# A change to a kernel

A Trainium2 kernel in Tile for eight cores. Each change is traced through the code before it is run; then its result is given, and at the end why.

## The inputs

From the reference program:

~~~python
kernel_name = 'mk_seq_preln_d1_jaxref_r8_300691'
~~~

The reference program's inputs, by name, type and shape, before any split over the cores:

~~~text
L0_attn_x: bfloat16 [16, 256, 128]
L0_attn_W_qkv: bfloat16 [128, 384]
L0_attn_ln_gamma: bfloat16 [8]
L0_attn_ln_beta: bfloat16 [8]
L0_attn_W_proj: bfloat16 [128, 128]
L0_attn_b_proj: bfloat16 [128]
L0_ffn_Wqkv: bfloat16 [6, 128, 3072]
L0_ffn_q_scale: bfloat16 [6, 64]
L0_ffn_k_scale: bfloat16 [6, 64]
L0_ffn_Wo: bfloat16 [6, 1024, 128]
L0_ffn_ln_g: bfloat16 [6, 128]
L0_ffn_ln_b: bfloat16 [6, 128]
L0_ffn_W1: bfloat16 [6, 128, 682]
L0_ffn_b1: bfloat16 [6, 682]
L0_ffn_W2: bfloat16 [6, 341, 128]
L0_ffn_b2: bfloat16 [6, 128]
~~~

## The kernel

This version passes the check below. Lines that stand in the diff are not repeated here, as marked.

~~~python
import math
import numpy as np
import concourse.tile as tile
from concourse import mybir
BF = mybir.dt.bfloat16
F32 = mybir.dt.float32
A = mybir.AluOpType
F = mybir.ActivationFunctionType
# ... lines 9 to 14 stand in the diff
def input_shard_spec():
    return {"L0_attn_x": (("core_a", "core_b", "hbm"), None, None)}
def _tables():
    half = np.arange(0, 64, 2, dtype=np.float64)
    inv_freq = 1.0 / 10000.0 ** (half / 64)
    t = np.arange(T, dtype=np.float64)
    ang = inv_freq[:, None] * t[None, :]
    base = (half + 0.4 * 64) / (1.4 * 64)
    power = (t - T // 2) / 16
    sc = base[:, None] ** power[None, :]
# ... lines 25 to 31 stand in the diff
    p = np.arange(128)
    ident = np.eye(128)
# ... lines 34 to 46 stand in the diff
    nxt = np.where(a[None, :] <= p[:, None] % 32, 0.0, -1e30)
    m = np.concatenate([own, nxt], 1)
    mask = np.tile(m[:, None, :], (1, 8, 1))
    mask[:, 7, 32:] = -1e30
# ... lines 51 to 58 stand in the diff
        o += v.shape[1]
    return np.concatenate([np.asarray(v, np.float32) for v in parts.values()], 1), off
def _npbf(x):
    import ml_dtypes
    return x.astype(ml_dtypes.bfloat16)
class K:
    def __init__(self, tc, ins, outs):
        self.tc, self.nc, self.ins, self.outs = tc, tc.nc, ins, outs
# ... lines 67 to 156 stand in the diff
        s0 = cp.tile([128, 32], F32, name="s0")
        nc.vector.tensor_reduce(s0[:], src, axis=mybir.AxisListType.X, op=A.add)
# ... lines 159 to 189 stand in the diff
                nc.gpsimd.tensor_tensor(
                    Ws[:, qk, :, h],
                    W[:, qk * 1024 : qk * 1024 + 1024].rearrange("p (g r h d) -> p g r h d", g=4, r=4, h=2)[:, :, :, h],
                    self.qsb[:, qk, l, h].unsqueeze(1).unsqueeze(1).broadcast_to((128, 4, 4, 32)), A.mult)
        b1 = self.lp.tile([128, 6], F32, name=n("b1e"), tag="b1e")
        pb = self.ps()
        for ag in range(2):
# ... lines 197 to 208 stand in the diff
                               reason="act table order")
    def act(self, out, in_, f, **kw):
        i = self.nc.scalar.activation(out, in_, f, **kw)
        if f in (F.Ln, F.Exp, F.Gelu):
            self.dep(i, self.tab)
            self.users.append(i)
        return i
    def table(self, name):
        i = self.nc.scalar.preload_act_table_set(name)
        for u in self.users:
            self.dep(i, u)
        if self.tab is not None:
            self.dep(i, self.tab)
        self.tab, self.users = i, []
    def ln(self, b, xb, out, g=None):
        nc = self.nc
        xc = self.ps()
        nc.tensor.matmul(xc[:, 0:T], self.c["cen"], xb, start=True, stop=True)
        sq = self.w(b, "lnsq", [T])
        self.act(sq[:], xc[:, 0:T], F.Square)
        va = self.ps()
        nc.tensor.matmul(va[:, 0:T], self.c["ones"], sq[:], start=True, stop=True)
        lg = self.w(b, "lnlg", [T], F32)
        self.act(lg[:], va[:, 0:T], F.Ln, bias=1e-5)
# ... lines 233 to 248 stand in the diff
        for t in range(2):
            nc.tensor.transpose(px[:, 128 * t : 128 * t + 128], self.xin[:, 2 * b + t, :], c["ident"])
        xT = self.w(b, "xT", [T], F32)
        nc.vector.tensor_copy(xT[:], px[:, 0:T])
# ... lines 253 to 259 stand in the diff
        qn = []
        for qk in range(2):
            pq = self.ps()
            nc.tensor.matmul(pq[:, 0:T], self.W0c[:, qk].rearrange("p h d -> p (h d)"), z[:], start=True, stop=True)
            sq = self.w(b, f"q0s{qk}", [T])
            self.act(sq[:], pq[:, 0:T], F.Square)
            pv = self.ps()
            nc.tensor.matmul(pv[:, 0:T], c["bd8"], sq[:], start=True, stop=True)
            lg = self.w(b, f"q0l{qk}", [T], F32)
            self.act(lg[:], pv[:, 0:T], F.Ln, bias=1e-5)
            rs = self.w(b, f"q0r{qk}", [T], F32)
            self.act(rs[:], lg[:], F.Exp, scale=-0.5)
            q = self.w(b, f"q0n{qk}", [T])
            nc.vector.scalar_tensor_tensor(q[:], pq[:, 0:T], gam, rs[:], A.mult, A.mult)
            qn.append(q)
        q = self.w(b, "q0f", [T])
        nc.vector.tensor_scalar(q[:], qn[0][:], bet, None, A.add)
        km = self.w(b, "k0m", [4, T])
        hmf = self.hmf
        for cc in range(4):
            nc.vector.tensor_scalar(km[:, cc], qn[1][:], bet, hmf[:, cc : cc + 1], A.add, A.mult)
        Vm = self.Vm[b]
        for w2 in range(2):
            pv = self.ps()
            nc.tensor.matmul(pv[:, 0:128], z[:, 128 * w2 : 128 * w2 + 128], self.W0[:, 256:384], start=True, stop=True)
            for cc in range(4):
                nc.scalar.activation(
                    Vm[:, w2, cc].rearrange("p (R k) -> p R k", R=4)[:, :, 8 * cc : 8 * cc + 8],
                    pv[:, 0:128].rearrange("p (R k) -> p R k", R=4)[:, :, 8 * cc : 8 * cc + 8], F.Copy)
        yield
        P = self.w(b, "P", [4, 4, 2, 64])
        S = [self.ps() for _ in range(4)]
        for cc in range(4):
            for w2 in range(2):
                for u in range(2):
                    for R in range(4):
                        t0 = 128 * w2 + 64 * u
                        nc.tensor.matmul(S[R][64 * u : 64 * u + 64, (cc * 2 + w2) * 64 : (cc * 2 + w2) * 64 + 64],
                                         km[32 * R : 32 * R + 32, cc, t0 : t0 + 64], q[32 * R : 32 * R + 32, t0 : t0 + 64],
                                         start=True, stop=True)
        for R in range(4):
            self.act(P[:, R].rearrange("p a b c -> p (a b c)"), S[R][:], F.Exp)
        yield
        O = [self.ps() for _ in range(2)]
        for od in range(2):
            for w2 in range(2):
                for cc in range(4):
                    for R in range(4):
                        for u in range(2):
                            col = od * 128 + w2 * 64
                            lh = Vm[64 * u : 64 * u + 64, w2, cc, 32 * R : 32 * R + 32] if od == 0 else \
                                c["onesc"][64 * u : 64 * u + 64, 32 * cc : 32 * cc + 32]
                            nc.tensor.matmul(O[u][32 * R : 32 * R + 32, col : col + 64], lh,
                                             P[64 * u : 64 * u + 64, R, cc, w2, :], start=cc == 0, stop=cc == 3)
        On = self.w(b, "O0n", [2, 2, 64])
        for u in range(2):
            lg = self.w(b, f"o0l{u}", [128], F32)
            self.act(lg[:], O[u][:, 128:256], F.Ln)
            rs = self.w(b, f"o0r{u}", [128], F32)
            self.act(rs[:], lg[:], F.Exp, scale=-1.0)
            nc.vector.tensor_tensor(On[:, :, u], O[u][:, 0:128].rearrange("p (w q) -> p w q", w=2),
                                    rs[:].rearrange("p (w q) -> p w q", w=2), A.mult)
        y = self.ps()
        nc.tensor.matmul(y[:, 0:T], self.Wp0[:], On[:].rearrange("p a b c -> p (a b c)"), start=True, stop=True)
        x1 = self.w(b, "x1", [T], F32)
        bp = self.vT[:, self.vi["bp"] : self.vi["bp"] + 1]
# ... lines 326 to 357 stand in the diff
            pv = self.ps()
            for wi in range(2):
                w = 2 * w2 + wi
                for r in range(4):
# ... lines 362 to 438 stand in the diff
                    nc.tensor.matmul(O[r][64 * cc : 64 * cc + 64, j * T + 32 * w : j * T + 32 * w + n],
# ... lines 440 to 495 stand in the diff
        with tc.sbuf_pool(name="cp", bufs=1) as self.cp, tc.sbuf_pool(name="lp", bufs=2) as self.lp, \
                tc.sbuf_pool(name="wp", bufs=1) as self.wp, tc.psum_pool(name="pp", bufs=4) as self.pp:
# ... lines 498 to 515 stand in the diff
                            next(s[b])
# ... lines 517 to 529 stand in the diff
~~~

## The check

Each version is built for the chip and then run in the instruction-level simulator with its race detector on. The run must end, and the outputs must be finite and agree with the reference within bounds. A version can fail by a data race, a semaphore race, a deadlock, NaN or inf, wrong values, a read of memory that it has not written, or a refusal by the build. The simulator fills memory that was never written with NaN and refuses most reads of bytes that still belong to an earlier tile. Tile gives a tile its slot at its first write; tiles of one tag take their slots in the order in which the code first writes them, while other ready work may be reordered; a deadlock over slots is found when the kernel is built.

## Change 1, to the kernel above

~~~diff
--- before.py
+++ after.py
@@ -9,6 +9,7 @@
 LNEXP = "natural_log_exp_and_others"
 GELU = "gelu_and_others"
 DEPTH = 6
+OFFSET = 6
 T = 256
 DI = 341
 CH = ((0, 128), (128, 128), (256, 85))
@@ -25,7 +26,7 @@
     c = np.cos(ang)
     tn = np.sin(ang) / c
     perm = np.arange(T).reshape(2, 4, 32).transpose(0, 2, 1).reshape(-1)
-    ctab = np.stack([c * sc, (c / sc)[:, perm]], 1)
+    ctab = np.stack([c * sc, (c / sc)[:, perm]], 1) * 1024.0
     ctab = np.tile(ctab, (4, 1, 1)).reshape(128, 2 * T)
     tk = tn[:, perm]
     ttab = np.tile(np.stack([tn, -tn, tk, -tk], 1), (4, 1, 1)).reshape(128, 4 * T)
@@ -34,13 +35,12 @@
     cen = np.eye(128) - 1.0 / 128
     ones = np.full((128, 128), 1.0 / 128)
     bd8 = (p[:, None] // 8 == p[None, :] // 8) / 8.0
-    cen8 = np.eye(128) - bd8
     j = np.arange(32)
-    oneh = np.stack([(j[None, :] == qk * 4 + p[:, None] // 32) * 1.0 for qk in range(2)], 1).reshape(128, 64)
-    selb = np.concatenate([(p[:, None] % 32 == qk * 4 + p[None, :] // 32) * 1.0 for qk in range(2)], 1)
+    oneh = (j[None, :] % 4 == p[:, None] // 32) * 1.0
+    selb = np.concatenate([(p[:, None] == 32 * g + p[None, :] // 32) * 1.0 for g in range(4)], 1)
     seld = (p[:, None] // 32 == j[None, :] % 4) * 1.0
     selr = np.concatenate(
-        [((p[:, None] % 32 == r) & ((p[:, None] // 32) % 2 == p[None, :] // 64)) * 1.0 for r in range(4)], 1
+        [(p[:, None] == 64 * (p[None, :] // 64) + 32 * jj + r) * 1.0 for r in range(4) for jj in range(2)], 1
     )
     a = np.arange(32)
     own = np.where(a[None, :] >= p[:, None] % 32, 0.0, -1e30)
@@ -51,8 +51,8 @@
     mask = mask.reshape(128, 512)
     hm = np.stack([((p // 8) % 4 == cc) * 1.0 for cc in range(4)], 1)
     onesc = np.stack([np.tile(((np.arange(32) // 8) == cc) * 1.0, (128, 1)) for cc in range(4)], 1).reshape(128, 128)
-    parts = dict(ident=ident, cen=cen, ones=ones, bd8=bd8, cen8=cen8, oneh=oneh, selb=selb, seld=seld, selr=selr,
-                 mask=mask, hm=hm, onesc=onesc, ctab=ctab, ttab=ttab)
+    parts = dict(ident=ident, cen=cen, ones=ones, bd8=bd8, hm=hm, onesc=onesc, oneh=oneh, selb=selb, seld=seld, selr=selr,
+                 mask=mask, ctab=ctab, ttab=ttab)
     off, o = {}, 0
     for k, v in parts.items():
         off[k] = (o, v.shape[1])
@@ -67,90 +67,65 @@
     def ps(self, shape=(128, 512), dt=F32, tag="ps"):
         self.n = getattr(self, "n", 0) + 1
         return self.pp.tile(list(shape), dt, name=f"ps{self.n}", tag=tag)
-    SHARE = dict(sq="sv", v="sv", rb="rC", On="kr", q0l0="fa", q0l1="fa", q0r0="fb", q0r1="fb", lnlg="fa", lnrs="fb",
-                 sm="fa", dlg="fa", o0l0="fa", o0l1="fa", o0r0="fb", o0r1="fb", lnsq="ba", q0s0="ba", q0s1="ba",
-                 q0n0="bb", q0n1="bb", xb="bc", z="bd", x1b="bc", q0f="bd2", xs="xs", xn="bc", O0n="bd", xo="bc")
+    SHARE = dict(q0l0="fa", q0l1="fa", q0r0="fb", q0r1="fb", lnlg="fa", lnrs="fb", lk="fa", lq="fa", dlg="fa",
+                 o0l0="fa", o0l1="fa", o0r0="fb", o0r1="fb", lnsq="ba", q0s0="ba", q0s1="ba", q0n0="bb", q0n1="bb",
+                 xb="bc", z="bd", x1b="bc", q0f="bd2", xn="bc", O0n="bd", xo="bc", xn0="fb", vk="v", vq="v",
+                 P="sqk", rb="sqq")
+    TWO = ("fa", "fb", "ba", "bb", "bc", "xs", "xf", "v")
     def w(self, b, name, shape, dt=BF):
         self.n = getattr(self, "n", 0) + 1
         tag = self.SHARE.get(name, name)
         return self.wp.tile([128] + list(shape), dt, name=f"{name}_{b}_{self.n}", tag=f"{tag}_{b}",
-                            bufs=2 if tag in ("fa", "fb", "ba", "bb", "xs", "xf") else 1)
+                            bufs=2 if tag in self.TWO else 1)
+    def hp(self, n=200):
+        return self.tc.high_priority(offset=n)
     def setup(self):
         nc, ins = self.nc, self.ins
         cp = self.cp
         tab, off = _tables()
         dt = nc.inline_tensor(_npbf(tab), name="ctables")
         x = ins["L0_attn_x"]
+        g = nc.gpsimd
         self.xin = cp.tile([128, 4, 128], BF, name="xin")
         nc.sync.dma_start(out=self.xin[:], in_=x[:, :, :].rearrange("b (t p) c -> p (b t) c", p=128))
         ct = cp.tile([128, tab.shape[1]], BF, name="ct")
         a0 = off["oneh"][0]
         nc.sync.dma_start(out=ct[:, 0:a0], in_=dt[:, 0:a0])
         self.W0 = cp.tile([128, 384], BF, name="W0")
-        nc.sync.dma_start(out=self.W0[:], in_=ins["L0_attn_W_qkv"][:, :])
-        nc.sync.dma_start(out=ct[:, a0:], in_=dt[:, a0:])
+        nc.scalar.dma_start(out=self.W0[:], in_=ins["L0_attn_W_qkv"][:, :])
+        self.Wp0 = cp.tile([128, 128], BF, name="Wp0")
+        nc.scalar.dma_start(out=self.Wp0[:], in_=ins["L0_attn_W_proj"][:, :])
         self.c = {k: ct[:, o : o + n] for k, (o, n) in off.items()}
-        self.Wp0 = cp.tile([128, 128], BF, name="Wp0")
-        nc.sync.dma_start(out=self.Wp0[:], in_=ins["L0_attn_W_proj"][:, :])
+        self.tabs = (ct, dt, a0)
         vec = cp.tile([96, 128], BF, name="vec")
         nc.vector.memset(vec[:], 0.0)
         self.vi = {}
-        g = nc.gpsimd
         r = 0
+        for nm, key in (("gam", "L0_attn_ln_gamma"), ("bet", "L0_attn_ln_beta")):
+            self.vi[nm] = r
+            g.dma_start(out=vec[r : r + 1, :].rearrange("o (h d) -> o h d", d=8),
+                        in_=ins[key][:].unsqueeze(0).unsqueeze(0).broadcast_to((1, 16, 8)))
+            r += 1
         def put(name, n, src, cols=(0, 128)):
             nonlocal r
             self.vi[name] = r
             g.dma_start(out=vec[r : r + n, cols[0] : cols[1]], in_=src)
             r += n
         put("bp", 1, ins["L0_attn_b_proj"][:].unsqueeze(0))
-        for nm, key in (("gam", "L0_attn_ln_gamma"), ("bet", "L0_attn_ln_beta")):
-            self.vi[nm] = r
-            g.dma_start(out=vec[r : r + 1, :].rearrange("o (h d) -> o h d", d=8),
-                        in_=ins[key][:].unsqueeze(0).unsqueeze(0).broadcast_to((1, 16, 8)))
-            r += 1
+        self.vi["qs"] = r
+        for qk, key in enumerate(("L0_ffn_q_scale", "L0_ffn_k_scale")):
+            g.dma_start(out=vec[r : r + 12, :].rearrange("a (q p) -> a q p", q=4),
+                        in_=ins[key][:, :].rearrange("l (h p) -> (l h) p", h=2).unsqueeze(1).broadcast_to((12, 4, 32)))
+            r += 12
+        qsb = cp.tile([128, 2, 6, 64], BF, name="qsb")
+        for qk, key in enumerate(("L0_ffn_q_scale", "L0_ffn_k_scale")):
+            g.dma_start(out=qsb[:, qk], in_=ins[key][:, :].unsqueeze(0).broadcast_to((128, 6, 64)))
         put("lng", 6, ins["L0_ffn_ln_g"][:, :])
         put("lnb", 6, ins["L0_ffn_ln_b"][:, :])
-        put("b2", 6, ins["L0_ffn_b2"][:, :])
         for ag in range(2):
             for c, (o, n) in enumerate(CH):
                 put(f"b1_{ag}{c}", 6, ins["L0_ffn_b1"][:, ag * DI + o : ag * DI + o + n], (0, n))
-        self.vi["qs"] = r
-        for qk, key in enumerate(("L0_ffn_q_scale", "L0_ffn_k_scale")):
-            for rr in range(4):
-                g.dma_start(out=vec[r : r + 12, 32 * rr : 32 * rr + 32],
-                            in_=ins[key][:, :].rearrange("l (h p) -> (l h) p", h=2))
-            r += 12
-        nv = r
-        qsb = cp.tile([128, 2, 6, 64], BF, name="qsb")
-        for qk, key in enumerate(("L0_ffn_q_scale", "L0_ffn_k_scale")):
-            g.dma_start(out=qsb[:, qk], in_=ins[key][:, :].unsqueeze(0).broadcast_to((128, 6, 64)))
-        pv = self.ps()
-        nc.tensor.matmul(pv[:, 0:nv], vec[0:nv, :], self.c["ident"][0:nv, 0:nv], start=True, stop=True)
-        self.vT = cp.tile([128, nv], F32, name="vT")
-        nc.vector.tensor_copy(self.vT[:], pv[:, 0:nv])
-        self.vTb = cp.tile([128, nv], BF, name="vTb")
-        nc.vector.tensor_copy(self.vTb[:], pv[:, 0:nv])
-        q0 = self.vi["qs"]
-        qv = cp.tile([128, 24], F32, name="qv")
-        t1 = cp.tile([128, 24], F32, name="t1")
-        nc.vector.tensor_tensor(t1[:], self.vT[:, q0 : q0 + 24], self.vT[:, q0 : q0 + 24], A.mult)
-        nc.vector.tensor_scalar(t1[:], t1[:], 1e-24, 2e-12, A.is_lt, A.mult)
-        nc.vector.tensor_tensor(qv[:], self.vT[:, q0 : q0 + 24], t1[:], A.add)
-        nc.vector.tensor_tensor(qv[:], qv[:], qv[:], A.mult)
-        inv = cp.tile([128, 24], F32, name="inv")
-        nc.vector.reciprocal(inv[:], qv[:])
-        self.wsel = cp.tile([128, 2, 12, 32], BF, name="wsel")
-        for qk in range(2):
-            nc.vector.tensor_tensor(
-                self.wsel[:, qk],
-                self.c["oneh"][:, qk * 32 : qk * 32 + 32].unsqueeze(1).broadcast_to((128, 12, 32)),
-                inv[:, qk * 12 : qk * 12 + 12].unsqueeze(2).broadcast_to((128, 12, 32)), A.mult)
-        t2 = cp.tile([128, 768], F32, name="t2")
-        qf = qsb[:].rearrange("p a b c -> p (a b c)")
-        nc.vector.tensor_tensor(t2[:], qf, qf, A.mult)
-        nc.vector.tensor_scalar(t2[:], t2[:], 1e-24, 2e-12, A.is_lt, A.mult)
-        self.qsb = cp.tile([128, 2, 6, 2, 32], BF, name="qsbc")
-        nc.vector.tensor_tensor(self.qsb[:].rearrange("p a b c d -> p (a b c d)"), qf, t2[:], A.add)
+        self.vec, self.nv, self.qraw = vec, r, qsb
         W0c = cp.tile([128, 2, 16, 8], BF, name="W0c")
         self.W0c = W0c
         src = self.W0[:, 0:256].rearrange("p (h d) -> p h d", d=8)
@@ -159,31 +134,77 @@
         nc.vector.tensor_scalar(s0[:], s0[:], 0.125, None, A.mult)
         nc.vector.tensor_tensor(W0c[:].rearrange("p a h d -> p (a h) d"), src,
                                 s0[:].unsqueeze(2).broadcast_to((128, 32, 8)), A.subtract)
-        self.kbd, self.Vm = [], []
+        self.hmf = cp.tile([128, 4], F32, name="hmf")
+        nc.vector.tensor_copy(self.hmf[:], self.c["hm"])
+        self.kbd, self.Vm, self.On, self.hh, self.acc = [], [], [], [], []
         for b in range(2):
             vm = cp.tile([128, 2, 4, 128], BF, name=f"Vm{b}")
-            nc.gpsimd.memset(vm[:], 0.0)
+            g.memset(vm[:].rearrange("p a b c -> p (a b c)").bitcast(F32), 0.0)
             self.Vm.append(vm)
         for b in range(2):
             kb = cp.tile([128, 4, 2, 2, 4, 128], BF, name=f"kbd{b}")
-            nc.gpsimd.memset(kb[:], 0.0)
+            (nc.vector if b == 0 else g).memset(kb[:].rearrange("p a b c d e -> p (a b c d e)").bitcast(F32), 0.0)
             self.kbd.append(kb)
+            on = cp.tile([128, 4, 2, 258], BF, name=f"On{b}")
+            g.memset(on[:, :, :, ::257], 0.0)
+            self.On.append(on)
+            hh = cp.tile([128, 3, 258], BF, name=f"hh{b}")
+            g.memset(hh[:], 0.0)
+            g.memset(hh[64:96, 2, 1:257], 1.0)
+            self.hh.append(hh)
         self.L = {}
+    def setup2(self):
+        nc, cp = self.nc, self.cp
+        nv = self.nv
+        ct, dt, a0 = self.tabs
+        nc.sync.dma_start(out=ct[:, a0:], in_=dt[:, a0:])
+        pv = self.ps()
+        nc.tensor.matmul(pv[:, 0:nv], self.vec[0:nv, :], self.c["ident"][0:nv, 0:nv], start=True, stop=True)
+        self.vT = cp.tile([128, nv], F32, name="vT")
+        nc.vector.tensor_copy(self.vT[:], pv[:, 0:nv])
+        self.vTb = cp.tile([128, nv], BF, name="vTb")
+        nc.vector.tensor_copy(self.vTb[:], pv[:, 0:nv])
+    def setup3(self):
+        nc, cp = self.nc, self.cp
+        q0 = self.vi["qs"]
+        qv = cp.tile([128, 24], F32, name="qv")
+        t1 = cp.tile([128, 24], F32, name="t1")
+        nc.vector.tensor_tensor(t1[:], self.vT[:, q0 : q0 + 24], self.vT[:, q0 : q0 + 24], A.mult)
+        nc.vector.tensor_scalar(t1[:], t1[:], 1e-24, 2e-12, A.is_lt, A.mult)
+        nc.vector.tensor_tensor(qv[:], self.vT[:, q0 : q0 + 24], t1[:], A.add)
+        nc.vector.scalar_tensor_tensor(qv[:], qv[:], 2.0**-20, qv[:], A.mult, A.mult)
+        inv = cp.tile([128, 24], F32, name="inv")
+        nc.vector.reciprocal(inv[:], qv[:])
+        self.wsel = cp.tile([128, 24, 32], BF, name="wsel")
+        nc.vector.tensor_tensor(self.wsel[:], self.c["oneh"].unsqueeze(1).broadcast_to((128, 24, 32)),
+                                inv[:].unsqueeze(2).broadcast_to((128, 24, 32)), A.mult)
+        t2 = cp.tile([128, 768], F32, name="t2")
+        qf = self.qraw[:].rearrange("p a b c -> p (a b c)")
+        nc.gpsimd.tensor_tensor(t2[:], qf, qf, A.mult)
+        nc.gpsimd.tensor_scalar(t2[:], t2[:], 1e-24, 2e-12, A.is_lt, A.mult)
+        self.qsb = cp.tile([128, 2, 6, 2, 32], BF, name="qsbc")
+        nc.gpsimd.tensor_tensor(self.qsb[:].rearrange("p a b c d -> p (a b c d)"), qf, t2[:], A.add)
     def load_layer(self, l):
         nc, ins = self.nc, self.ins
         n = lambda s: f"{s}{l}"
         W = self.lp.tile([128, 3072], BF, name=n("W"), tag="W")
         nc.sync.dma_start(out=W[:], in_=ins["L0_ffn_Wqkv"][l, :, :])
         Wo = self.lp.tile([128, 4, 2, 128], BF, name=n("Wo"), tag="Wo")
-        src = ins["L0_ffn_Wo"][l, :, :].rearrange("(j c r d) n -> c r j d n", j=2, c=2, r=4, d=64)
+        src = ins["L0_ffn_Wo"][l, :, :].rearrange("(c jr d) n -> c d jr n", c=2, jr=8, d=64)
         for c in range(2):
-            for r in range(4):
-                nc.sync.dma_start(out=Wo[64 * c : 64 * c + 64, r], in_=src[c, r].rearrange("j d n -> d j n"))
+            nc.sync.dma_start(out=Wo[64 * c : 64 * c + 64].rearrange("p r j n -> p (r j) n"), in_=src[c])
         W1 = self.lp.tile([128, 2 * DI], BF, name=n("W1"), tag="W1")
         nc.sync.dma_start(out=W1[:], in_=ins["L0_ffn_W1"][l, :, :])
         W2 = self.lp.tile([128, 3, 128], BF, name=n("W2"), tag="W2")
-        for c, (o, k) in enumerate(CH):
-            nc.sync.dma_start(out=W2[0:k, c], in_=ins["L0_ffn_W2"][l, o : o + k, :])
+        nc.sync.dma_start(out=W2[:, 0:2], in_=ins["L0_ffn_W2"][l, 0:256, :].rearrange("(c p) n -> p c n", c=2))
+        nc.sync.dma_start(out=W2[0:85, 2], in_=ins["L0_ffn_W2"][l, 256:341, :])
+        nc.sync.dma_start(out=W2[85:86, 2], in_=ins["L0_ffn_b2"][l : l + 1, :])
+        self.L[l] = dict(W=W, Wo=Wo, W1=W1, W2=W2)
+    def prep_layer(self, l):
+        nc = self.nc
+        n = lambda s: f"{s}{l}"
+        L = self.L[l]
+        W, W1 = L["W"], L["W1"]
         Ws = self.lp.tile([128, 2, 4, 2, 4, 32], BF, name=n("Ws"), tag="Ws")
         for qk in (1, 0):
             for h in range(2):
@@ -197,12 +218,9 @@
             for c, (o, k) in enumerate(CH):
                 nc.tensor.matmul(pb[0:k, ag * 3 + c : ag * 3 + c + 1], W1[:, ag * DI + o : ag * DI + o + k],
                                  self.vTb[:, self.vi["lnb"] + l : self.vi["lnb"] + l + 1], start=True, stop=True)
-        for ag in range(2):
-            for c, (o, k) in enumerate(CH):
-                vi = self.vi[f"b1_{ag}{c}"] + l
-                nc.vector.tensor_tensor(b1[0:k, ag * 3 + c : ag * 3 + c + 1], pb[0:k, ag * 3 + c : ag * 3 + c + 1],
-                                        self.vT[0:k, vi : vi + 1], A.add)
-        self.L[l] = dict(W=W, Wo=Wo, W1=W1, W2=W2, Ws=Ws, b1=b1)
+        vi = self.vi["b1_00"] + l
+        nc.vector.tensor_tensor(b1[:], pb[:, 0:6], self.vT[:, vi : vi + 31 : 6], A.add)
+        L["Ws"], L["b1"] = Ws, b1
     def dep(self, a, b):
         self.tc.add_manual_dep(a.ins, b.ins.name,
                                mybir.DependencyInfo(mybir.DependencyClass.NoSync, mybir.DependencyReason.DATA),
@@ -233,16 +251,9 @@
         rs = self.w(b, "lnrs", [T], F32)
         self.act(rs[:], lg[:], F.Exp, scale=-0.5)
         if g is None:
-            nc.vector.tensor_tensor(out, xc[:, 0:T], rs[:], A.mult)
+            out(xc[:, 0:T], rs[:])
         else:
             nc.vector.scalar_tensor_tensor(out, xc[:, 0:T], g, rs[:], A.mult, A.mult)
-    def shift(self, b, xf):
-        xs = self.w(b, "xs", [T])
-        nc = self.nc
-        nc.vector.tensor_copy(xs[0:64, :], xf[0:64, :])
-        nc.vector.tensor_copy(xs[64:128, 1:T], xf[64:128, 0 : T - 1])
-        nc.vector.memset(xs[64:128, 0:1], 0.0)
-        return xs
     def attn0(self, b):
         nc, c = self.nc, self.c
         px = self.ps(dt=BF, shape=(128, 1024))
@@ -253,7 +264,7 @@
         xb = self.w(b, "xb", [T])
         nc.vector.tensor_copy(xb[:], px[:, 0:T])
         z = self.w(b, "z", [T])
-        self.ln(b, xb[:], z[:])
+        self.ln(b, xb[:], lambda xc, rs: nc.vector.tensor_tensor(z[:], xc, rs, A.mult))
         yield
         gam = self.vT[:, self.vi["gam"] : self.vi["gam"] + 1]
         bet = self.vT[:, self.vi["bet"] : self.vi["bet"] + 1]
@@ -326,32 +337,84 @@
         nc.vector.scalar_tensor_tensor(x1[:], y[:, 0:T], bp, xT[:], A.add, A.add)
         x1b = self.w(b, "x1b", [T])
         nc.vector.scalar_tensor_tensor(x1b[:], y[:, 0:T], bp, xT[:], A.add, A.add)
-        xf = self.w(b, "xf", [T], F32)
-        self.ln(b, x1b[:], xf[:])
-        self.x1[b], self.xf[b] = x1, xf
+        yield
+        xf = self.w(b, "xf", [T + 1], F32)
+        xs = self.w(b, "xs", [T + 1])
+        nc.gpsimd.memset(xf[0:64, T : T + 1], 0.0)
+        nc.gpsimd.memset(xf[64:128, 0:1], 0.0)
+        def skew(xc, rs):
+            nc.vector.tensor_tensor(xf[0:64, 0:T], xc[0:64, :], rs[0:64, :], A.mult)
+            nc.vector.tensor_tensor(xf[64:128, 1 : T + 1], xc[64:128, :], rs[64:128, :], A.mult)
+            nc.vector.tensor_copy(xs[:], xf[:])
+        self.ln(b, x1b[:], skew)
+        self.x1[b], self.xf[b], self.xs[b] = x1, xf, xs
         yield
     def layer(self, b, l):
         nc, c = self.nc, self.c
         L = self.L[l]
-        xs = self.shift(b, self.xf[b])
-        xp = xs[:].rearrange("p (v w a) -> p v a w", v=2, w=4)
-        raw = self.w(b, "raw", [4, 2, 2, T])
-        sq = self.w(b, "sq", [4, 2, 2, T])
-        for g in range(4):
-            for qk in (1, 0):
+        xs = self.xs[b]
+        x0 = xs[:, 0:T]
+        xp = x0.rearrange("p (v w a) -> p v a w", v=2, w=4)
+        raw = [self.w(b, "rawq", [4, 2, T]), self.w(b, "rawk", [4, 2, T])]
+        sq = [self.w(b, "sqq", [4, 2, T]), self.w(b, "sqk", [4, 2, T])]
+        rC = [self.w(b, "rCq", [4, T]), self.w(b, "rCk", [4, T])]
+        rot = [self.w(b, "qr", [4, 2, T]), self.w(b, "kr", [4, 2, T])]
+        def rawp(qk):
+            for g in range(4):
                 pq = self.ps()
                 for h in range(2):
                     o = pq[:, h * T : h * T + T]
                     nc.tensor.matmul(o if qk == 0 else o.rearrange("p (v a w) -> p v a w", v=2, w=4),
-                                     L["Ws"][:, qk, g, h].rearrange("p r d -> p (r d)"), xs[:] if qk == 0 else xp,
+                                     L["Ws"][:, qk, g, h].rearrange("p r d -> p (r d)"), x0 if qk == 0 else xp,
                                      start=True, stop=True)
-                self.act(raw[:, g, qk].rearrange("p h t -> p (h t)"), pq[:], F.Copy)
-            r2 = raw[:, g].rearrange("p a h t -> p (a h t)")
-            s2 = sq[:, g].rearrange("p a h t -> p (a h t)")
-            if g % 2 == 0:
-                nc.gpsimd.tensor_tensor(s2, r2, r2, A.mult)
+                self.act(raw[qk][:, g].rearrange("p h t -> p (h t)"), pq[:], F.Copy)
+                eng = nc.vector if qk == 1 else nc.gpsimd
+                r2 = raw[qk][:, g].rearrange("p h t -> p (h t)")
+                eng.tensor_tensor(sq[qk][:, g].rearrange("p h t -> p (h t)"), r2, r2, A.mult)
+        def rmsp(qk):
+            ss = self.ps()
+            for h in range(2):
+                for g in range(4):
+                    nc.tensor.matmul(ss[32 * g : 32 * g + 32, 0:T], self.wsel[:, qk * 12 + 2 * l + h], sq[qk][:, g, h],
+                                     start=h == 0, stop=h == 1)
+            lg = self.w(b, "lk" if qk else "lq", [T], F32)
+            rr = self.w(b, "rk" if qk else "rq", [T])
+            with self.hp():
+                self.act(lg[:], ss[:, 0:T], F.Ln, bias=1e-30)
+                self.act(rr[:], lg[:], F.Exp, scale=-0.5)
+            for g2 in range(2):
+                pr = self.ps()
+                for gi in range(2):
+                    g = 2 * g2 + gi
+                    nc.tensor.matmul(pr[:, gi * T : gi * T + T], c["selb"][:, 128 * g : 128 * g + 128], rr[:],
+                                     start=True, stop=True)
+                nc.vector.scalar_tensor_tensor(
+                    rC[qk][:, 2 * g2 : 2 * g2 + 2], pr[:].rearrange("p (g t) -> p g t", g=2), 1e12 / 1024,
+                    c["ctab"][:, qk * T : qk * T + T].unsqueeze(1).broadcast_to((128, 2, T)), A.min, A.mult)
+        def rotp(qk, G):
+            gs = slice(2 * G, 2 * G + 2)
+            u = raw[qk]
+            v = self.w(b, "vk" if qk else "vq", [2, 2, T])
+            nc.vector.tensor_tensor(u[:, gs], raw[qk][:, gs], rC[qk][:, gs].unsqueeze(2).broadcast_to((128, 2, 2, T)), A.mult)
+            tt = c["ttab"][:, 2 * T * qk : 2 * T * qk + 2 * T].rearrange("p (h t) -> p h t", h=2)
+            nc.vector.tensor_tensor(v[:, :, ::-1], u[:, gs], tt.unsqueeze(1).broadcast_to((128, 2, 2, T)), A.mult)
+            eng = nc.gpsimd if (qk == 0 and G == 1) else nc.vector
+            if eng is nc.gpsimd:
+                for g in range(2):
+                    eng.tensor_tensor(rot[qk][:, 2 * G + g], u[:, 2 * G + g], v[:, g], A.add)
             else:
-                nc.vector.tensor_tensor(s2, r2, r2, A.mult)
+                eng.tensor_tensor(rot[qk][:, gs], u[:, gs], v[:], A.add)
+            if qk == 1:
+                for r in range(4):
+                    nc.sync.dma_start(
+                        out=self.kbd[b][32 * r : 32 * r + 32, gs, :, :, r].rearrange("p g h w t -> p (g h w) t"),
+                        in_=rot[1][32 * r : 32 * r + 32, gs].rearrange("p g h (w t) -> p (g h w) t", w=2))
+        rawp(1)
+        yield
+        rawp(0)
+        yield
+        rmsp(1)
+        yield
         V = self.w(b, "V", [8, 4, 64])
         Wv = L["W"][:, 2048:3072].rearrange("p (g r d) -> p r g d", g=4, r=4)
         for w2 in range(4):
@@ -362,77 +425,52 @@
                     nc.tensor.matmul(pv[32 * r : 32 * r + 32, wi * 256 : wi * 256 + 256].rearrange("p (g d) -> p g d", g=4),
                                      xs[:, 32 * w : 32 * w + 32], Wv[:, r], start=True, stop=True)
             self.act(V[:, 2 * w2 : 2 * w2 + 2].rearrange("p w g d -> p (w g d)"), pv[:], F.Copy)
-        yield
-        ss = self.ps()
-        for i, (qk, h) in enumerate(((0, 0), (0, 1), (1, 0), (1, 1))):
-            for g in range(4):
-                nc.tensor.matmul(ss[32 * g : 32 * g + 32, 0:T], self.wsel[:, qk, 2 * l + h], sq[:, g, qk, h],
-                                 start=i == 0, stop=i == 3)
-        sm = self.w(b, "sm", [T], F32)
-        nc.vector.tensor_scalar(sm[:], ss[:, 0:T], 1e-24, None, A.max)
-        self.act(sm[:], sm[:], F.Ln, scale=2.0**20)
-        rr = self.w(b, "rr", [T])
-        self.act(rr[:], sm[:], F.Exp, scale=-0.5, bias=self.bias10[:, 0:1])
-        rC = self.w(b, "rC", [4, 2, T])
+        rotp(1, 0)
+        yield
+        rotp(1, 1)
+        rmsp(0)
+        yield
+        rotp(0, 0)
+        yield
+        rotp(0, 1)
+        yield
+        q = rot[0]
+        P = self.w(b, "P", [4, 8, 64])
+        dn = self.ps()
         for g in range(4):
-            pr = self.ps()
-            for qk in range(2):
-                nc.tensor.matmul(pr[:, qk * T : qk * T + T], c["selb"][32 * g : 32 * g + 32, 128 * qk : 128 * qk + 128],
-                                 rr[32 * g : 32 * g + 32, :], start=True, stop=True)
-            nc.vector.tensor_tensor(rC[:, g].rearrange("p a t -> p (a t)"), pr[:], c["ctab"], A.mult)
-        yield
-        u = raw
-        v = self.w(b, "v", [4, 2, 2, T])
-        qk_t = [self.w(b, "qr", [4, 2, T]), self.w(b, "kr", [4, 2, T])]
-        kbd = self.kbd[b]
-        for qk in (1, 0):
-            nc.vector.tensor_tensor(u[:, :, qk], raw[:, :, qk], rC[:, :, qk].unsqueeze(2).broadcast_to((128, 4, 2, T)), A.mult)
-            tt = c["ttab"][:, 2 * T * qk : 2 * T * qk + 2 * T].rearrange("p (h t) -> p h t", h=2).unsqueeze(1).broadcast_to((128, 4, 2, T))
-            nc.vector.tensor_tensor(v[:, :, qk, ::-1], u[:, :, qk], tt, A.mult)
-            eng = nc.vector
-            eng.tensor_tensor(qk_t[qk][:], u[:, :, qk], v[:, :, qk], A.add)
-            if qk == 1:
-                for r in range(4):
-                    nc.sync.dma_start(out=kbd[32 * r : 32 * r + 32, :, :, :, r].rearrange("p g h w t -> p (g h w) t"),
-                                      in_=qk_t[1][32 * r : 32 * r + 32].rearrange("p g h (w t) -> p (g h w) t", w=2))
-        yield
-        q = qk_t[0]
-        P = self.w(b, "P", [4, 8, 64])
-        for g in range(4):
-            S = self.ps()
+            S = self.ps(tag="po")
             nc.tensor.matmul(S[:], c["ident"], c["mask"], start=True, stop=False, skip_group_check=True)
             for w in range(8):
                 n = 64 if w < 7 else 32
                 for h in range(2):
-                    nc.tensor.matmul(S[:, 64 * w : 64 * w + n], kbd[:, g, h, w // 4].rearrange("p r (a w) -> p (r a) w", w=4)[:, :, w % 4],
+                    nc.tensor.matmul(S[:, 64 * w : 64 * w + n],
+                                     self.kbd[b][:, g, h, w // 4].rearrange("p r (a w) -> p (r a) w", w=4)[:, :, w % 4],
                                      q[:, g, h, 32 * w : 32 * w + n], start=False, stop=(w == 7 and h == 1),
                                      skip_group_check=True)
             self.act(P[:, g].rearrange("p w t -> p (w t)"), S[:], F.Exp, scale=8.0)
-        yield
-        dn = self.ps()
-        for g in range(4):
             nc.tensor.matmul(dn[32 * g : 32 * g + 32, 0:T], c["seld"], P[:, g, :, 0:32], start=True, stop=False,
                              skip_group_check=True)
-        for g in range(4):
             nc.tensor.matmul(dn[32 * g : 32 * g + 32, 32:T], c["seld"], P[:, g, 0:7, 32:64], start=False, stop=True,
                              skip_group_check=True)
+            if g == 1:
+                yield
         lg = self.w(b, "dlg", [T], F32)
-        self.act(lg[:], dn[:, 0:T], F.Ln)
         rec = self.w(b, "rec", [T])
-        self.act(rec[:], lg[:], F.Exp, scale=-1.0)
+        with self.hp():
+            self.act(lg[:], dn[:, 0:T], F.Ln)
+            self.act(rec[:], lg[:], F.Exp, scale=-1.0)
+        yield
         rb = self.w(b, "rb", [4, 2, T])
-        for j in range(2):
-            for r2 in range(2):
-                pr = self.ps()
-                for ri in range(2):
-                    r = 2 * r2 + ri
-                    nc.tensor.matmul(pr[:, ri * T : ri * T + T], c["selr"][64 * j : 64 * j + 64, 128 * r : 128 * r + 128],
-                                     rec[64 * j : 64 * j + 64, :], start=True, stop=True)
-                self.act(rb[:, 2 * r2 : 2 * r2 + 2, j], pr[:].rearrange("p (r t) -> p r t", r=2), F.Copy)
-        On = self.w(b, "On", [4, 2, T])
+        for r in range(4):
+            pr = self.ps()
+            for j in range(2):
+                nc.tensor.matmul(pr[:, j * T : j * T + T], c["selr"][:, 128 * (2 * r + j) : 128 * (2 * r + j) + 128],
+                                 rec[:], start=True, stop=True)
+            self.act(rb[:, r], pr[:].rearrange("p (j t) -> p j t", j=2), F.Copy)
+        On = self.On[b]
         O = [self.ps(tag="po") for _ in range(4)]
         for g in range(4):
-            cc, j = g % 2, g // 2
+            cc, j = g // 2, g % 2
             for w in range(8):
                 n = 64 if w < 7 else 32
                 for r in range(4):
@@ -440,56 +478,85 @@
                                      V[32 * r : 32 * r + 32, w, g, :], P[32 * r : 32 * r + 32, g, w, 0:n],
                                      start=w == 0, stop=w == 7, skip_group_check=True)
         for r in range(4):
-            nc.vector.tensor_tensor(On[:, r].rearrange("p j t -> p (j t)"), O[r][:], rb[:, r].rearrange("p j t -> p (j t)"),
-                                    A.mult)
+            nc.vector.tensor_tensor(On[:, r, :, 1 : T + 1], O[r][:].rearrange("p (j t) -> p j t", j=2), rb[:, r], A.mult)
         yield
         y = self.ps()
+        WoV = L["Wo"][:].rearrange("p r j n -> p (r j) n")
         for r in range(4):
             for j in range(2):
-                nc.tensor.matmul(y[:, 0:T], L["Wo"][:, r, j], On[:, r, j], start=(r == 0 and j == 0), stop=(r == 3 and j == 1))
-        xa = self.w(b, "xa", [T], F32)
-        nc.vector.tensor_tensor(xa[:], y[:, 0:T], self.xf[b][:], A.add)
-        xs2 = self.shift(b, xa)
+                for hf in range(2):
+                    nc.tensor.matmul(y[64 * hf : 64 * hf + 64, 0 : T + 1], WoV[:, j * 4 + r, 64 * hf : 64 * hf + 64],
+                                     On[:, r, j, 1 - hf : 258 - hf], start=(r == 0 and j == 0), stop=(r == 3 and j == 1))
+        xs2 = self.w(b, "xs", [T + 1])
+        xa = self.w(b, "xa", [T + 1], F32)
+        with self.hp():
+            nc.vector.tensor_tensor(xs2[:], y[:, 0 : T + 1], self.xf[b][:], A.add)
+        nc.vector.tensor_tensor(xa[:], y[:, 0 : T + 1], self.xf[b][:], A.add)
         xn = self.w(b, "xn", [T])
-        self.ln(b, xs2[:], xn[:], self.vT[:, self.vi["lng"] + l : self.vi["lng"] + l + 1])
+        with self.hp():
+            self.ln(b, xs2[:, 0:T], xn[:], self.vT[:, self.vi["lng"] + l : self.vi["lng"] + l + 1])
+        yield
         ge = self.w(b, "ge", [3, T])
-        hh = self.w(b, "hh", [3, T])
+        hh = self.hh[b]
         pf = []
-        for ci, (o, k) in enumerate(CH):
-            p = self.ps()
-            pf.append(p)
-            for ag in (1, 0):
-                nc.tensor.matmul(p[0:k, ag * T : ag * T + T], L["W1"][:, ag * DI + o : ag * DI + o + k], xn[:],
-                                 start=True, stop=True)
-        for ci, (o, k) in enumerate(CH):
-            if ci == 0:
-                self.table(GELU)
-            self.act(ge[0:k, ci], pf[ci][0:k, T : 2 * T], F.Gelu, bias=L["b1"][0:k, 3 + ci : 4 + ci])
-            nc.vector.scalar_tensor_tensor(hh[0:k, ci], pf[ci][0:k, 0:T], L["b1"][0:k, ci : ci + 1], ge[0:k, ci], A.add, A.mult)
-        self.table(LNEXP)
-        y2 = self.ps()
-        for ci, (o, k) in enumerate(CH):
-            nc.tensor.matmul(y2[:, 0:T], L["W2"][0:k, ci], hh[0:k, ci], start=ci == 0, stop=ci == 2)
-        xf = self.w(b, "xf", [T], F32)
-        vb = self.vi["b2"] + l
-        nc.vector.scalar_tensor_tensor(xf[:], y2[:, 0:T], self.vT[:, vb : vb + 1], xa[:], A.add, A.add)
-        self.xf[b] = xf
+        with self.hp():
+            for ci, (o, k) in enumerate(CH):
+                p = self.ps(tag="po")
+                pf.append(p)
+                for ag in (1, 0):
+                    nc.tensor.matmul(p[0:k, ag * T : ag * T + T], L["W1"][:, ag * DI + o : ag * DI + o + k], xn[:],
+                                     start=True, stop=True)
+            for ci, (o, k) in enumerate(CH):
+                if ci == 0:
+                    self.table(GELU)
+                self.act(ge[0:k, ci], pf[ci][0:k, T : 2 * T], F.Gelu, bias=L["b1"][0:k, 3 + ci : 4 + ci])
+                nc.vector.scalar_tensor_tensor(hh[0:k, ci, 1 : T + 1], pf[ci][0:k, 0:T], L["b1"][0:k, ci : ci + 1],
+                                               ge[0:k, ci], A.add, A.mult)
+            self.table(LNEXP)
+            y2 = self.ps()
+            for ci, (o, k) in enumerate(CH):
+                k2 = 86 if ci == 2 else k
+                for hf in range(2):
+                    nc.tensor.matmul(y2[64 * hf : 64 * hf + 64, 0 : T + 1], L["W2"][0:k2, ci, 64 * hf : 64 * hf + 64],
+                                     hh[0:k2, ci, 1 - hf : 258 - hf], start=ci == 0, stop=ci == 2)
+            xsn = self.w(b, "xs", [T + 1])
+            nc.vector.tensor_tensor(xsn[:], y2[:, 0 : T + 1], xa[:], A.add)
+        xf = self.w(b, "xf", [T + 1], F32)
+        nc.vector.tensor_tensor(xf[:], y2[:, 0 : T + 1], xa[:], A.add)
+        self.xf[b], self.xs[b] = xf, xsn
         yield
     def fin(self, b):
         nc = self.nc
         xo = self.w(b, "xo", [T])
-        nc.vector.tensor_tensor(xo[:], self.xf[b][:], self.x1[b][:], A.add)
+        xf, x1 = self.xf[b], self.x1[b]
+        nc.vector.tensor_tensor(xo[0:64, :], xf[0:64, 0:T], x1[0:64, :], A.add)
+        nc.vector.tensor_tensor(xo[64:128, :], xf[64:128, 1 : T + 1], x1[64:128, :], A.add)
         for t in range(2):
             pt = self.ps(dt=BF, shape=(128, 1024))
             nc.tensor.transpose(pt[:, 0:128], xo[:, t::2], self.c["ident"])
             nc.vector.tensor_copy(self.mine[:, b, t], pt[:, 0:128])
         yield
     def stream(self, b):
-        yield from self.attn0(b)
+        at = self.attn0(b)
+        next(at)
+        if b == 0:
+            self.setup2()
+            self.load_layer(0)
+        yield
+        yield from at
         for l in range(DEPTH):
-            if b == 0:
-                self.load_layer(l)
-            yield from self.layer(b, l)
+            if b == 0 and l == 0:
+                self.setup3()
+                self.prep_layer(0)
+            it = self.layer(b, l)
+            for i, _ in enumerate(it):
+                if b == 1 and l + 1 < DEPTH and i == 1:
+                    self.load_layer(l + 1)
+                if b == 0 and l + 1 < DEPTH and i == 9:
+                    if l + 1 not in self.L:
+                        self.load_layer(l + 1)
+                    self.prep_layer(l + 1)
+                yield
         yield from self.fin(b)
     def run(self):
         tc, nc = self.tc, self.nc
@@ -498,18 +565,14 @@
             self.mine = self.cp.tile([128, 2, 2, 128], BF, name="mine")
             self.tab, self.users = None, []
             self.table(LNEXP)
-            self.bias10 = self.cp.tile([128, 1], F32, name="bias10")
-            nc.vector.memset(self.bias10[:], 10.0 * math.log(2.0))
             self.setup()
-            self.hmf = self.cp.tile([128, 4], F32, name="hmf")
-            nc.vector.tensor_copy(self.hmf[:], self.c["hm"])
-            self.x1, self.xf = [None, None], [None, None]
+            self.x1, self.xf, self.xs = [None, None], [None, None], [None, None]
             s = [self.stream(0), self.stream(1)]
             done = [False, False]
             i = 0
             while not all(done):
                 for b in range(2):
-                    if b == 1 and i < 3:
+                    if b == 1 and i < OFFSET:
                         continue
                     if not done[b]:
                         try:
@@ -517,13 +580,13 @@
                         except StopIteration:
                             done[b] = True
                 i += 1
-            every = self.w(0, "v", [8, 512])
-            with tc.collective(replica_groups=[list(range(8))], shared_outs=[every[:]], sems=1) as cc:
+            every = self.kbd[0][:, 0:2].rearrange("p g h w r t -> p (g h w r t)").rearrange("p (r f) -> p r f", r=8)
+            with tc.collective(replica_groups=[list(range(8))], shared_outs=[every], sems=1) as cc:
                 (recv,) = cc.sems
-                cc.remote_dma_broadcast_einops(every[:], self.mine[:].rearrange("p b t c -> p (b t c)"), remote_sem=recv,
+                cc.remote_dma_broadcast_einops(every, self.mine[:].rearrange("p b t c -> p (b t c)"), remote_sem=recv,
                                                repeat="R p f -> S p R f")
-                cc.wait_inc(recv, 16, acquire=[every[:]])
+                cc.wait_inc(recv, 16, acquire=[every])
             nc.sync.dma_start(out=self.outs[0][:, :, :].rearrange("(r b) (p t) c -> p r b (t c)", b=2, t=2),
-                              in_=every[:].rearrange("p r (b f) -> p r b f", b=2))
+                              in_=every.rearrange("p r (b f) -> p r b f", b=2))
 def kernel(tc: tile.TileContext, ins: dict, outs: list) -> None:
     K(tc, ins, outs).run()
~~~

### Trace

1. The diff, hunk by hunk.
- `OFFSET = 6` replaces the literal 3 in `run`.
- `ctab` is scaled by 1024. `oneh`, `selb` and `selr` are rebuilt, `cen8` goes, and `hm`/`onesc` move before `oneh`.
- `SHARE`/`TWO`: P goes to tag `sqk`, rb to `sqq`, vk/vq to `v`; `bc`, `xs` and `v` have two slots. `hp` is added.
- `setup` is split into `setup`, `setup2` and `setup3`. The rows of `vec` are reordered, and persistent `On` and `hh` tiles of width 258 appear.
- `load_layer` merges DMAs and puts b2 in `W2[85:86, 2]`. `prep_layer` makes Ws and b1, with one add for b1.
- `ln` takes a callback; `shift` goes; xf and xs become 257 wide and skewed.
- `layer` is re-staged: raw, sq and rC are split per q/k, and S moves to tag `po`.
- `fin`, `stream` and `run` are reordered, and `every` becomes a view of `kbd[0]`.

2. Do the tables still arrive before use? `a0 = off["oneh"][0]`, so the first DMA carries ident, cen, ones, bd8, hm and onesc, which are all that attn0 and `hmf` read. The rest is loaded in `setup2`, and oneh is first read in `setup3`. Closed.

3. Is every row of `vec` that is read also written? The counts are gam 1, bet 1, bp 1, qs 24, lng 6, lnb 6, b1 36, so nv = 75 of 96. The memset covers the tile first, so the 85-wide b1 rows hold zeros past column 85. `vT[:]` copies `pv[:, 0:nv]`, which one 128-row matmul filled. Closed.

4. Does the norm keep its scale? qv becomes q²·2^-20, so inv = 2^20/q² and the sum is 2^20·ss. `Exp` with -0.5 gives 2^-10/sqrt(ss). It is clamped at 1e12/1024 and multiplied by a table holding ×1024, which gives ctab/sqrt(ss) capped at 1e12 as before. With q = 2e-12, inv is near 2.6e29, finite in bf16. For g = 1, rows 32..63 of `ss` hold head `m % 4`, and `selb` picks row 32·1 + m//32, the matching head.

5. Does the head order for Wo survive? Now `cc, j = g // 2, g % 2`, so g = 2cc + j. The source row is c·512 + (j·4+r)·64 + d = (g·4+r)·64 + d. `WoV[:, j * 4 + r]` reads that index. The denominator row is 32g + r = 64cc + 32j + r, which `selr` block 2r + j selects. All agree.

6. Does the skew read unwritten edges? `On[:, :, :, ::257]` zeroes columns 0 and 257; the products fill 1..256. For hf = 0 the read is 1:258, for hf = 1 it is 0:257. Each gives 257 columns, under 512. hh is zeroed whole; rows 64..95 of chunk 2 then get 1.0, and Gelu products overwrite 0..84, leaving row 85 at one for b2. `hh[0:86, 2]` meets `W2[0:86, 2]`, written by two DMAs. xf gets memsets at `xf[0:64, 256]` and `xf[64:128, 0]`. Closed.

7. Do two accumulation groups clear each other? In y and y2 the hf halves use partitions 0..63 and 64..127. The Trainium skill's PSUM page says that a start clears bits only in the bank and the quadrants written, so these are independent. In O, g = 0 (cc 0, j 0) ends before g = 1 starts in the same quadrants at columns 256..511. Bits clear, but data stay.

8. Can slots deadlock? `dn` holds one of four `ps` slots from g = 0 over the yield at g = 1. b0 layer 0 starts at trip 5 and b1's at trip 11, so b0 stage 7 stands beside b1 stage 1, `rawp(0)`. Those four `ps` tiles are each freed by a Copy, using the other three slots in turn. `dn` then needs only `po` slots for S, freed by Exp. No cycle follows. The two slots per weight tag also suffice: layer l+1 is loaded when b1 is in layer l, after both streams have issued all of l-1.

9. Do sqk/P and sqq/rb overlap? Each is 2048 bf16 per partition. `rmsp(1)` reads sqk before P is written, and `rmsp(0)` reads sqq before rb. Closed by code order.

10. Does the widened b1 add read only what was written? The writer in `prep_layer` is `nc.tensor.matmul(pb[0:k, ag * 3 + c : ag * 3 + c + 1], ...)` with k from `CH = ((0, 128), (128, 128), (256, 85))`.
- ag 0: columns 0 and 1 get rows 0..127; column 2 gets rows 0..84.
- ag 1: columns 3 and 4 get rows 0..127; column 5 gets rows 0..84.

The former add read `pb[0:k, ...]` for each chunk. The new one is `nc.vector.tensor_tensor(b1[:], pb[:, 0:6], self.vT[:, vi : vi + 31 : 6], A.add)`, all 128 partitions. The vT side is six columns, vi to vi+30, in ag-major order, fully written. The PSUM side includes rows 85..127 of columns 2 and 5.

11. Does anything else write those rows? pb is a fresh `self.ps()` tile and the lines between contain only the six matmuls; no memset covers it. Could the 85-column matmul reach the whole quadrant? The PSUM page says that the inactive partitions of a written quadrant keep their data and only get the bit set, and rows 96..127 lie in a quadrant that matmul does not touch. So 43 rows in two columns hold either never-written bytes or bytes of the earlier `ps` tile in that slot.

12. Does it matter that the results are unused? Later reads are `L["b1"][0:k, 3 + ci : 4 + ci]` and `[0:k, ci : ci + 1]`, so rows 85..127 never reach an output. The read itself still takes place, and the check refuses such a read, by a vector add, of unwritten or earlier-tile bytes. It happens at `prep_layer(0)`, on every schedule.

13. Is `every` sized right? `kbd[0][:, 0:2]` has 2·2·2·4·128 = 4096 elements, or 8×512, and all readers come earlier in the code. `Ln` with `bias=1e-30` has the form of the existing `bias=1e-5`; whether the builder treats the new constant alike is not shown.

14. Weighing: the arithmetic, skew and slots hold. The certain fault is the b1 add over partitions that the 85-row chunk never fills. It comes in the first layer's preparation, before any output, so the forecast is a refused read of unwritten or stale PSUM.

Verdict before the run: it reads memory that it has not written, or goes out of bounds (chance of passing: 12 in 100).

### Result

The version read memory that it had not written, or went out of bounds.

~~~text
concourse.bass_interp.WorkerFailure: Worker process crashed during simulation: 1 (exit code 1), 2 (exit code 1), 3 (exit code 1), 4 (exit code 1), 5 (exit code 1), 6 (exit code 1), 7 (exit code 1), 8 (exit code 1)
Worker 1 raised RuntimeError: Attempt to read data for psum tensor ps49_497 (id: 20) accessed memory that's potentially conflicting with
- ps33_313 (line 69, id: 16)
(The other workers' errors are in this exception's `raised`, and on stderr.)
~~~

## Trying a fix

Steps 10 to 12 found this. Counting the names that `ps` and `w` hand out, `ps49` is `pb` in `prep_layer(0)`, and `ps33` is `O[1]` of `attn0`. Each chunk needs its own row limit; pairing the two `ag` columns per chunk keeps most of the merge.

~~~diff
--- before.py
+++ after.py
@@ -220,5 +220,7 @@
                                  self.vTb[:, self.vi["lnb"] + l : self.vi["lnb"] + l + 1], start=True, stop=True)
         vi = self.vi["b1_00"] + l
-        nc.vector.tensor_tensor(b1[:], pb[:, 0:6], self.vT[:, vi : vi + 31 : 6], A.add)
+        for c, (o, k) in enumerate(CH):
+            nc.vector.tensor_tensor(b1[0:k, c : c + 4 : 3], pb[0:k, c : c + 4 : 3],
+                                    self.vT[0:k, vi + 6 * c : vi + 6 * c + 19 : 18], A.add)
         L["Ws"], L["b1"] = Ws, b1
     def dep(self, a, b):
~~~

Each add now covers columns c and c + 3 over exactly the k rows that their matmuls wrote. The matching vT columns lie 18 apart; the largest slice end is 39 + 5 + 12 + 19 = 75, the width of vT. Later reads of b1 keep to the same rows. Everything after the first layer's preparation is still unrun, so a hidden race or stale read in the re-staged layer or in the final broadcast is the main risk. Chance of passing: 83 in 100.

The patched version passed the check.

The run confirms that the chunk-wise rows let the whole check pass, and the check found no second fault; the patched version was not run on a chip. The patch cures the fault: the add no longer reads partitions 85 to 127 of columns 2 and 5. It gives up part of the merge, one add becoming three per layer where the kernel before the change had six. The other hunks were tested only together.

## Why change 1 failed

The deciding rule is the checker's, shown by the message: most reads, this vector add's among them, are refused when their bytes still belong to an earlier tile, whether or not the result is used. Before the change each add took `0:k` of its own column, the same rows as its matmul, so no read went past what this tile had written.

On a chip (not run) the add would take stale values, but they reach no output; the matmuls are ordered before the add. Only the checker objects.

The trace in hindsight. Steps 10 and 11 decided it, and they hold; step 12 correctly keeps the stale rows away from the output. Step 11 left open whether the bytes were never written or an earlier tile's; the message settles that they belonged to an earlier tile. Step 8 follows `dn` of b0 only, not that of b1 beside the next layer of b0; the slots did not deadlock in the patched version. Step 13's doubt over `bias=1e-30` is settled too, as that line stands in the patched version, which passed.

To carry over. When several sliced adds over chunks of unequal height are merged into one full-height operation, compare the partitions read in each column with those its matmuls wrote, even where the extra results are never used.
